# A change to a kernel

A Trainium2 kernel in raw Bass. Each change is traced through the code before it is run; then its result is given, and at the end why.

## The inputs

From the reference program:

~~~python
kernel_name = 'mk_seq_preln_d2_jaxref_r8_c55f4f'
~~~

The reference program's inputs, by name, type and shape:

~~~text
L0_attn_x: float32 [4, 1024, 128]
L0_attn_Wq: float32 [128, 128]
L0_attn_bq: float32 [128]
L0_attn_Wk: float32 [128, 128]
L0_attn_bk: float32 [128]
L0_attn_Wv: float32 [128, 128]
L0_attn_bv: float32 [128]
L0_attn_Wo: float32 [128, 128]
L0_attn_bo: float32 [128]
L0_ffn_W1: float32 [8, 128, 512]
L0_ffn_b1: float32 [8, 512]
L0_ffn_W2: float32 [8, 512, 128]
L0_ffn_b2: float32 [8, 128]
L0_ffn_Wr: float32 [128, 8]
L0_ffn_br: float32 [8]
L0_ffn_gamma: float32 [128]
L0_ffn_beta: float32 [128]
L1_attn_W_qkv: float32 [384, 128]
L1_attn_b_qkv: float32 [384]
L1_attn_W_out: float32 [128, 128]
L1_attn_b_out: float32 [128]
L1_ffn_gate_w: float32 [8, 128]
L1_ffn_w_gate: float32 [8, 128, 176]
L1_ffn_w_up: float32 [8, 128, 176]
L1_ffn_w_down: float32 [8, 176, 128]
L1_ffn_sw_gate: float32 [128, 352]
L1_ffn_sw_up: float32 [128, 352]
L1_ffn_sw_down: float32 [352, 128]
~~~

## The kernel

This version passes the check below. Parts that the changes do not touch are left out, as marked.

~~~python
from contextlib import ExitStack
import numpy as np
import concourse.bass as bass
from concourse import mybir
ALU = mybir.AluOpType
ACT = mybir.ActivationFunctionType
AX = mybir.AxisListType.X
F32 = mybir.dt.float32
BF16 = mybir.dt.bfloat16
I32 = mybir.dt.int32
U32 = mybir.dt.uint32
P = 128
B, SEQ, D = 4, 1024, 128
H, HD = 16, 8
TOK = B * SEQ
NT = TOK // P
IB = SEQ // P
CT = 4
CW = CT * P
NCH = TOK // CW
CB = NCH // B
SPLIT = 3
TERMS = SPLIT * SPLIT
STACK = TERMS * HD
LN_EPS = 1e-5
# ... lines 26 to 28 left out
KEEP = int(SEQ * 0.3)
QSCALE1 = 2.0 ** -34
SCALE1 = float(D) ** -0.5 / QSCALE1
SGN_KEEP = float(2 * KEEP - SEQ)
MISS = 1.0 - SGN_KEEP
Z_KEEP = 0.5250
PDF_KEEP = 0.41
ROUNDS = KEEP // 8
SIDE = 0.5
GONE = -1.0e30
def tile_slots(eng, iters, tiles, tail, slot):
    for h in range(tiles):
        slot(0, h)
    with eng.Fori(1, iters) as it:
        for h in range(tiles):
            slot(it, h)
    for h in range(tail):
        slot(iters, h)
def lagged(it, h, lag, tiles, total):
    n = it * tiles + (h - lag)
    if isinstance(it, int) and not 0 <= n < total:
        return None
    return n
def pool_copy(pool, k, dst, src):
    return pool.tensor_tensor(dst, src, k.ones[:, 0:1].broadcast_to([P, src.shape[-1]]), ALU.mult)
class Core:
    pass
def build(nc, inp, out):
    k = Core()
    with ExitStack() as ctx:
        def sb(name, shape, dt=F32):
            return ctx.enter_context(nc.sbuf_tensor(name, shape, dt))
        k.q_parts = nc.dram_tensor("q_parts", (SPLIT, B * D, SEQ), BF16, kind="Internal").ap()
        k.k_parts = nc.dram_tensor("k_parts", (SPLIT, B * D, SEQ), BF16, kind="Internal").ap()
        k.v_rows = [nc.dram_tensor("v_rows", (TOK, D), F32, kind="Internal").ap(),
                    nc.dram_tensor("v_ones", (TOK, H * (HD + 1)), F32, kind="Internal").ap()]
        k.route_w = nc.dram_tensor("route_w", (B, 2), F32, kind="Internal").ap()
        k.route_i = nc.dram_tensor("route_i", (B, 2), U32, kind="Internal").ap()
# ... lines 67 to 86 left out
        with ExitStack() as part:
            project(nc, k, 0, None)
            ctxT = part.enter_context(nc.sbuf_tensor("ctxT", [P, B * H // 4, SEQ], F32))
# ... lines 90 to 92 left out
        with ExitStack() as part:
            stats = [part.enter_context(nc.sbuf_tensor(f"search{i}", [P, NT * H], F32)) for i in range(3)]
            project(nc, k, 1, stats)
            ctx_all = part.enter_context(nc.sbuf_tensor("ctx1", [P, NT, D], F32))
# ... lines 97 to 99 left out
def setup(nc, k, inp):
    freed = []
    with ExitStack() as ctx:
        def sem(name):
            freed.append(nc.alloc_semaphore(name))
            return freed[-1]
        raw = ctx.enter_context(nc.sbuf_tensor("raw_w", [P, 4, D], F32))
        raw_b1 = ctx.enter_context(nc.sbuf_tensor("raw_b1", [E0 * FC0, P], F32))
        raw_gate = ctx.enter_context(nc.sbuf_tensor("raw_gate", [E1, D], F32))
        turned = ctx.enter_context(nc.psum_tensor("turned", [P, 4, D], F32))
        turned_g = ctx.enter_context(nc.psum_tensor("turned_g", [P, E1 + E0 * FC0], F32))
# ... lines 111 to 127 left out
        def _(sp):
            for b in range(B):
                sp.dma_start(k.x[:, b * IB:(b + 1) * IB, :], xv[:, b * IB:(b + 1) * IB, :]).then_inc(loaded, 16)
            for dst, src in loads:
                sp.dma_start(dst, src).then_inc(loaded, 16)
            sp.wait_ge(cleared, 8)
            for j in range(4):
                sp.dma_start(k.wo_lanes[32 * j:32 * j + HD, :, :],
                             inp["L0_attn_Wo"].rearrange("(g j c) n -> j c g n", j=4, c=HD)[j]).then_inc(loaded, 16)
# ... lines 137 to 165 left out
        def _(pe):
            pe.wait_ge(loaded, 16 * (B + len(loads) + 4))
            pe.wait_ge(made, 8)
            for s in range(4):
                pe.transpose(turned[:, s, :], raw[:, s, :], k.ident[:, :])
            pe.transpose(turned_g[:, 0:E1], raw_gate[:, :], k.ident[0:E1, 0:E1])
            pe.transpose(turned_g[:, E1:], raw_b1[:, :], k.ident[0:E0 * FC0, 0:E0 * FC0]).then_inc(pe_done, 1)
        @block.vector
        def _(dve):
            dve.wait_ge(pe_done, 1)
            for s, w in enumerate((k.wq[1], k.wk[1], k.wv[1], k.wo[1])):
                dve.tensor_copy(w[:, :], turned[:, s, :])
            dve.tensor_copy(k.gateT[:, :], turned_g[:, 0:E1])
            dve.tensor_copy(k.b1T[:, :], turned_g[:, E1:])
            dve.tensor_scalar(k.bq[1][:, :], k.bq[1][:, :], QSCALE1, None, ALU.mult).then_inc(kept, 1)
            dve.wait_ge(kept, 1)
    nc.clear_and_free_semaphores(freed)
    nc.all_engine_barrier()
def project(nc, k, layer, search):
    lead = layer == 1
    with ExitStack() as ctx:
        def sem(name):
            return ctx.enter_context(nc.semaphore(f"p{layer}_{name}"))
        def sb(name, shape, dt=F32):
            return ctx.enter_context(nc.sbuf_tensor(f"p{layer}_{name}", shape, dt))
        def ps(name, shape):
            return ctx.enter_context(nc.psum_tensor(f"p{layer}_{name}", shape, F32))
        def pair(make, name, *a):
            return [make(f"{name}{c}", *a) for c in range(CB)]
        VB = 1 if lead else CB
# ... lines 196 to 198 left out
        SPLITS = SPLIT
# ... lines 200 to 209 left out
        if lead:
# ... lines 211 to 218 left out
            COV_V, COV_P = 9, 4
# ... lines 220 to 250 left out
            def normalize(n, c):
                for t in range(CT):
                    tile = n * CT + t
                    dve.tensor_scalar(xn[c][:, t, 0:D], k_tile(k.x, tile), mean[:, bass.ds(tile, 1)],
                                      rstd[:, bass.ds(tile, 1)], ALU.subtract, ALU.mult).then_inc(xn_s, 1)
# ... lines 256 to 435 left out
def attention0(nc, k, ctxT):
    G = 4
    ITERS = B * (H // G)
    A = [(i, j, lo, min(lo + CW, (i + 1) * P)) for i in range(IB - 1, -1, -1) for lo in range(0, (i + 1) * P, CW) for j in range(G)]
    GROUPS = [(hf, kb, max(hf * CW, kb * P), (hf + 1) * CW) for hf in range(2) for kb in range((hf + 1) * IB // 2)]
    NA, NG = len(A), len(GROUPS)
    NB_ = G * NG
    FIRST_HALF = (IB // 2)
    AHEAD = NA + NA // 2
    assert NA == NB_
    with ExitStack() as ctx:
        def sem(name):
            return ctx.enter_context(nc.semaphore(f"a0_{name}"))
        def sb(name, shape, dt=F32):
            return ctx.enter_context(nc.sbuf_tensor(f"a0_{name}", shape, dt))
# ... lines 451 to 457 left out
        S = [ctx.enter_context(nc.psum_tensor(f"a0_S{i}", [P, CW], F32)) for i in range(3)]
        ST = [ctx.enter_context(nc.psum_tensor(f"a0_ST{i}", [P, CW], F32)) for i in range(2)]
        O = [ctx.enter_context(nc.psum_tensor(f"a0_O{i}", [P, CW], F32)) for i in range(2)]
        extra = ctx.enter_context(nc.psum_tensor("a0_extra", [P, CW], F32))
# ... lines 462 to 479 left out
        def max_piece(it, p):
            if it is None:
                n = AHEAD + p
                return n // NA, n % NA, n
            x, r = (it + 1, p + NA // 2) if p < NA // 2 else (it + 2, p - NA // 2)
            return (None, None, None) if isinstance(it, int) and x >= ITERS else (x, r, it * NB_ + (AHEAD + p))
        def live(it):
            return it is not None and not (isinstance(it, int) and it >= ITERS)
        def topped(it, p, at):
            if it is None:
                return 0 if p == at - NA else None
            if p != at or (isinstance(it, int) and it + 1 >= ITERS):
                return None
            return it + 1
        before = lambda it: None if it is None or (isinstance(it, int) and it == 0) else it - 1
        half = lambda x: (x % 3) * (G * SEQ)
        TOPAT, TURNAT = NA // 2, NA // 2 + 2
        PV_LAG = G + 2
        COPY0, DEN0, RDEN0 = G * FIRST_HALF + 4, G * FIRST_HALF + 18, G * FIRST_HALF + 20
        COPY1, DEN1, RDEN1 = 4, 8, 10
        RSTEPS = 8
        @block.sync
        def _(sp):
            def load(x):
                for u in range(SPLIT):
                    for y in range(SPLIT):
                        rows = slice((u * SPLIT + y) * HD, (u * SPLIT + y + 1) * HD)
                        for dst, src, s in ((qs, k.q_parts, u), (ks, k.k_parts, y)):
                            sp.dma_start(dst[rows, bass.ds(half(x), G * SEQ)].rearrange("d (g t) -> d g t", g=G),
                                         src[s, bass.ds(x * G * HD, G * HD), :].rearrange("(g d) t -> d g t", d=HD)).then_inc(kq_in, 16)
            def load_v(x):
                sp.dma_start(vst[:, bass.ds(x % 2, 1), :, :].rearrange("p o i c -> p (o i) c"),
                             k.v_rows[0][bass.ds((x // 4) * SEQ, SEQ), bass.ds((x % 4) * (G * HD), G * HD)].rearrange("(i p) c -> p i c", p=P)).then_inc(v_in, 16)
            def store_max(x):
                sp.wait_ge(part_s, 4 * x + 4)
                for s in range(SPLIT):
                    sp.dma_start(qs[STACK + s:STACK + s + 1, bass.ds(half(x), G * SEQ)].rearrange("o (c q) -> o c q", q=P),
                                 parts[:, s, :]).then_inc(max_in, 16)
            def step(it):
                more = not (isinstance(it, int) and it + 2 >= ITERS)
                if more:
                    sp.wait_ge(score_s, NA * it + (AHEAD + 1))
                    load(it + 2)
                if not (isinstance(it, int) and it + 1 >= ITERS):
                    sp.wait_ge(vx_s, 2 * it + 1)
                    load_v(it + 1)
                    store_max(it + 1)
# ... lines 527 to 539 left out
        def _(pe):
            def slot(it, p):
# ... lines 542 to 554 left out
                if live(it):
                    hf, kb, lo, hi = GROUPS[p // G]
                    j = p % G
                    if p == 0:
                        pe.wait_ge(max_in, 16 * SPLIT * (it + 1))
                    if not (isinstance(it, int) and it == 0 and p < 2):
                        pe.wait_ge(e_done, it * NB_ + (p - 1))
                    diag = lo == kb * P
# ... lines 563 to 568 left out
                if live(xv) and (p - PV_LAG) % G == 0:
# ... lines 570 to 574 left out
                    if hf == 1 and kb == IB // 2:
                        pe.wait_ge(vx_s, 2 * xv + 2)
                    if gi in (0, FIRST_HALF) and not (isinstance(xv, int) and xv == 0):
                        pe.wait_ge(oc, 2 * xv - (1 if gi == 0 else 0))
                    for j in range(G):
# ... lines 580 to 587 left out
                if x is not None:
                    pe.wait_ge(top_s, x + 1)
                    if not (isinstance(x, int) and x < 2):
                        pe.wait_ge(rden_s, 2 * x - 2)
                    elif x == 1:
                        pe.wait_ge(part_s, 4 * x)
                    pe.transpose(extra[0:G * IB, 0:P], top[:, :], k.ident[:, :]).then_inc(turn_s, 1)
                if p == DEN0 and live(it):
                    pe.wait_ge(oc, 2 * it + 1)
                    if isinstance(it, int) and it + 1 >= ITERS:
                        pe.wait_ge(rden_s, 2 * it)
                    else:
# ... lines 600 to 603 left out
        def _(act):
            def slot(it, p):
                if live(it):
                    hf, kb, lo, hi = GROUPS[p // G]
                    gi = p // G
                    act.wait_ge(sturn_s, it * NB_ + (p + 1))
                    if p % G == 0 and not (isinstance(it, int) and it == 0 and gi < 4):
                        act.wait_ge(pv, it * NG + (gi - 3))
                    act.activation(eT[:, gi % 4, p % G, 0:hi - lo], ST[p % 2][:, 0:hi - lo], ACT.Exp, scale=SCALE0).then_inc(e_done, 1)
# ... lines 613 to 618 left out
        def _(pool):
            vxv = vx[:, :, :].rearrange("p i (j c) -> p i j c", c=32)
            def copy_v(x, part):
                src = vst[:, bass.ds(x % 2, 1), part * IB // 2:(part + 1) * IB // 2, :].rearrange("p o i c -> p (o i) c")
                pool.tensor_copy(vxv[:, part * IB // 2:(part + 1) * IB // 2, :, 0:HD],
                                 src.rearrange("p i (j d) -> p i j d", d=HD)).then_inc(vx_s, 1)
            def normalize(x, hf):
                pool.wait_ge(rden_s, 2 * x + hf + 1)
                pool.tensor_tensor(ctxT[:, bass.ds(x, 1), hf * CW:(hf + 1) * CW].rearrange("p o t -> p (o t)"),
                                   num[:, hf, :], rden[:, hf, :], ALU.mult).then_inc(ctx_s, 1)
            def step(it):
                first = isinstance(it, int) and it == 0
                if not first:
                    pool.wait_ge(pv, NG * it)
                    copy_v(it, 1)
                    normalize(it - 1, 1)
                normalize(it, 0)
                if not (isinstance(it, int) and it + 1 >= ITERS):
                    pool.wait_ge(v_in, 16 * it + 32)
                    pool.wait_ge(pv, NG * it + 8)
                    copy_v(it + 1, 0)
# ... lines 640 to 653 left out
        def _(dve):
# ... lines 655 to 657 left out
            def slot(it, p):
                x = topped(it, p, TOPAT)
                if x is not None:
                    dve.wait_ge(max_s, NA * x + NA)
                    if not (isinstance(x, int) and x == 0):
                        dve.wait_ge(turn_s, x)
                    dve.tensor_tensor(top[:, :], mx[:, 0, :], mx[:, 1, :], ALU.max).then_inc(top_s, 1)
# ... lines 665 to 673 left out
                if x is not None:
                    dve.wait_ge(turn_s, x + 1)
                    if not (isinstance(x, int) and x == 0):
                        dve.wait_ge(max_in, 16 * SPLIT * x)
                    dve.tensor_scalar(parts[:, 0, :], turned, -1.0, None, ALU.mult).then_inc(part_s, 1)
# ... lines 679 to 690 left out
                for at, hf, y in ((COPY1, 1, before(it)), (COPY0, 0, it)):
                    if p == at and live(y):
                        dve.wait_ge(pv, NG * y + (FIRST_HALF if hf == 0 else NG))
                        if not (isinstance(y, int) and y == 0):
                            dve.wait_ge(ctx_s, 2 * y + hf)
                        dve.tensor_copy(num[:, hf, :], O[hf][:, :]).then_inc(oc, 1)
# ... lines 697 to 705 left out
def out_project0(nc, k, ctxT):
    G = H // 4
    with ExitStack() as ctx:
        def sem(name):
            return ctx.enter_context(nc.semaphore(f"o0_{name}"))
        cT = [ctx.enter_context(nc.sbuf_tensor(f"o0_cT{c}", [P, G, CW], F32)) for c in range(CB)]
        y_ps = [ctx.enter_context(nc.psum_tensor(f"o0_y{c}", [P, CT, D], F32)) for c in range(CB)]
# ... lines 713 to 715 left out
        def _(pool):
            for n in range(NCH):
                x = k.x[:, n * CT:(n + 1) * CT, :]
                pool.tensor_tensor(x, x, k.bo_all[0][:, :].rearrange("p (o d) -> p o d", o=1).broadcast_to([P, CT, D]), ALU.add).then_inc(bias_s, 1)
        @block.scalar
        def _(act):
            with act.Fori(0, B) as b:
                for c in range(CB):
                    n = b * CB + c
                    act.wait_ge(y_s, n + 1)
                    act.activation(cT[c][:, :, :], ctxT[:, bass.ds(b * G, G), c * CW:(c + 1) * CW], ACT.Copy).then_inc(cT_s, 1)
        @block.tensor
        def _(pe):
            for c in range(CB):
                pe.nop().then_inc(y_s, 1)
            with pe.Fori(0, B) as b:
                for c in range(CB):
                    n = b * CB + c
                    pe.wait_ge(cT_s, n + 1)
                    pe.wait_ge(x_s, n + 1)
                    for t in range(CT):
                        for g in range(G):
                            mm = pe.matmul(y_ps[c][:, t, :], cT[c][:, g, t * P:(t + 1) * P], k.wo_lanes[:, g, :], start=(g == 0), stop=(g == G - 1))
                    mm.then_inc(y_s, 1)
        @block.vector
        def _(dve):
            for c in range(CB):
                dve.nop().then_inc(x_s, 1)
            with dve.Fori(0, B) as b:
                for c in range(CB):
                    n = b * CB + c
                    dve.wait_ge(bias_s, n + 1)
                    dve.wait_ge(y_s, n + CB + 1)
                    at = bass.ds(n * CT, CT)
                    dve.tensor_tensor(k.x[:, at, :], y_ps[c][:, :, :], k.x[:, at, :], ALU.add).then_inc(x_s, 1)
def out_project(nc, k, layer, ctx_all):
    with ExitStack() as ctx:
        def sem(name):
            return ctx.enter_context(nc.semaphore(f"o{layer}_{name}"))
        def sb(name, shape, dt=F32):
            return [ctx.enter_context(nc.sbuf_tensor(f"o{layer}_{name}{c}", shape, dt)) for c in range(CB)]
        def ps(name, shape):
            return [ctx.enter_context(nc.psum_tensor(f"o{layer}_{name}{c}", shape, F32)) for c in range(CB)]
# ... lines 759 to 763 left out
        def _(pool):
            with pool.Fori(0, B) as b:
                for c in range(CB):
                    n = b * CB + c
                    pool.wait_ge(turned, n + 1)
                    pool.tensor_copy(c_in[c][:, :, :], ctx_all[:, bass.ds(n * CT, CT), :]).then_inc(c_s, 1)
                    x = k.x[:, bass.ds(n * CT, CT), :]
                    pool.tensor_tensor(x, x, k.bo_all[layer][:, :].rearrange("p (o d) -> p o d", o=1).broadcast_to([P, CT, D]), ALU.add).then_inc(bias_s, 1)
# ... lines 772 to 792 left out
        def _(act):
            for c in range(CB):
                act.nop().then_inc(cT_s, 1)
            with act.Fori(0, B) as b:
                for c in range(CB):
                    n = b * CB + c
                    act.wait_ge(turned, CB + n + 1)
                    act.wait_ge(y_s, n + 1)
                    act.activation(cT[c][:, :], cT_ps[c][:, :], ACT.Copy).then_inc(cT_s, 1)
        @block.vector
        def _(dve):
            for c in range(CB):
                dve.nop().then_inc(x_s, 1)
            with dve.Fori(0, B) as b:
                for c in range(CB):
                    n = b * CB + c
                    dve.wait_ge(bias_s, n + 1)
                    dve.wait_ge(y_s, CB + n + 1)
                    at = bass.ds(n * CT, CT)
                    dve.tensor_tensor(k.x[:, at, :], y_ps[c][:, :, :], k.x[:, at, :], ALU.add).then_inc(x_s, 1)
def attention1(nc, k, search, ctx_all):
    QD, QUADS = H // 4, NT * H // 4
    ITERS, TOTAL = NT, NT * H
    first, step, base1 = search
    SEGS, WINDOW = 4, 16
    SW = SEQ // SEGS
    ROWS = STACK + SPLIT
    AWAY = -2.0 ** 40
    MASKS, RING = 4, 8
    with ExitStack() as ctx:
        def sem(name):
            return ctx.enter_context(nc.semaphore(f"a1_{name}"))
        def sb(name, shape, dt=F32):
            return ctx.enter_context(nc.sbuf_tensor(f"a1_{name}", shape, dt))
# ... lines 827 to 831 left out
        thr1 = sb("thr1", [P, H])
        z = sb("z", [P, RING, SEQ])
        zmax, negmax, left = sb("zmax", [P, H]), sb("negmax", [P, H]), sb("left", [P, H])
        parts, flip = sb("parts", [P, 2, 32], BF16), sb("flip", [P, 2, 32], BF16)
# ... lines 836 to 850 left out
        mask = sb("mask", [P, MASKS, SEQ], BF16)
        eT = sb("eT", [P, RING, SEQ])
        rden = sb("rden", [P, H])
        oT = sb("oT", [P, 2, P])
        S = [ctx.enter_context(nc.psum_tensor(f"a1_S{i}", [P, SEQ], F32)) for i in range(2)]
        ST = ctx.enter_context(nc.psum_tensor("a1_ST", [P, SEQ], F32))
        O = ctx.enter_context(nc.psum_tensor("a1_O", [P, P], F32))
        OT = ctx.enter_context(nc.psum_tensor("a1_OT", [P, 256], F32))
        FL = OT[0:1, 192:196]
# ... lines 860 to 866 left out
        flag_p, flag_v, gap_s = sem("flag_p"), sem("flag_v"), sem("gap")
        mask_s, turned = sem("mask"), sem("turned")
        pv, oc, ot, rd, normed = sem("pv"), sem("o_copied"), sem("o_turned"), sem("rden"), sem("normed")
        block = ctx.enter_context(nc.Block())
        C2, TOPL, SORT, HIT, FLAG, PICK = 1, 2, 3, 4, 4, 8
        TURN, PVL, OCL, OTL, NL = 9, 11, 13, 14, 15
        FLAG_P = FLAG + 1
        SORTS, PART_STEPS = 3, 5
        PV_PARTS = ((0, 3), (3, 6), (6, IB))
# ... lines 876 to 881 left out
            def load_q(it):
                at, b, i = (it % 2) * H * P, it // IB, it % IB
                for x, y, rows in terms:
                    sp.dma_start(qs[rows, at:at + H * P].rearrange("d (h t) -> d h t", h=H),
                                 k.q_parts[x, b * D:(b + 1) * D, i * P:(i + 1) * P].rearrange("(h d) t -> d h t", d=HD)).then_inc(q_in, 16)
            def load_k(b, g):
                at = b * D + g * 4 * HD
                for x, y, rows in terms:
                    sp.dma_start(ks[rows, g * 4 * SEQ:(g + 1) * 4 * SEQ].rearrange("d (h t) -> d h t", h=4),
                                 k.k_parts[y, at:at + 4 * HD, :].rearrange("(h d) t -> d h t", d=HD)).then_inc(k_in[g], 16)
            def load_v(b):
                sp.dma_start(v[:, :, :], k.v_rows[1][b * SEQ:(b + 1) * SEQ, :].rearrange("(i p) c -> p i c", p=P)).then_inc(v_in, 16)
            def store_max(q):
                sp.wait_ge(flip_s, q + 1)
                if q > 0:
                    sp.wait_ge(top_in, 16 * 4 * q)
                at = ((q // QD) % 2) * H * P + (q % QD) * 4 * P
                rows = qs[STACK:ROWS, at:at + 4 * P].rearrange("s (h g r) -> s h g r", h=4, g=4)
                for g in range(4):
                    sp.dma_start(rows[:, :, g, :], flip[32 * g:32 * g + 4 * SPLIT, q % 2, :]).then_inc(top_in, 16)
# ... lines 902 to 939 left out
        def _(pe):
# ... lines 941 to 943 left out
            def slot(it, h):
                n = lagged(it, h, 0, H, TOTAL)
                if n is not None:
                    if h == 0:
                        pe.wait_ge(q_in, 16 * TERMS * (it + 1))
                    if h % 4 == 0:
                        pe.wait_ge(k_in[h // 4], 16 * TERMS * (it // IB + 1))
                    if not (isinstance(it, int) and n < 2):
                        pe.wait_ge(z_s, n - 1)
                    qa = qs[0:STACK, bass.ds((it % 2) * H * P + h * P, P)]
# ... lines 954 to 956 left out
                for piece, (kb0, kb1) in enumerate(PV_PARTS):
# ... lines 958 to 961 left out
                    if piece == 0:
                        pe.wait_ge(e_done, nth(it, h, lag) + 1)
                        if not (isinstance(it, int) and nth(it, h, lag) == 3):
                            pe.wait_ge(oc, quad(it, h, lag))
                        if h0 == 0:
                            pe.wait_ge(v_in, 16 * ((it if h >= lag else it - 1) // IB + 1))
                    for kb in range(kb0, kb1):
                        for j in range(4):
                            head = slice((h0 + j) * (HD + 1), (h0 + j + 1) * (HD + 1))
                            mm = pe.matmul(O[32 * j:32 * j + HD + 1, :], v[:, kb, head], eT[:, h0 % RING + j, kb * P:(kb + 1) * P],
                                           start=(kb == 0), stop=(kb == IB - 1))
                    if kb1 == IB:
                        mm.then_inc(pv, 1)
                if lagged(it, h, FLAG_P, H, TOTAL) is not None and ends(h, FLAG_P):
                    q, h0 = quad(it, h, FLAG_P), (h - FLAG_P - 3) % H
                    pe.wait_ge(bad_s, q + 1)
                    if not (isinstance(it, int) and q == 0):
                        pe.wait_ge(flag_v, q)
                    pe.matmul(FL, k.ones[:, 0:1], twice[:, h0:h0 + 4], start=True, stop=False)
                    pe.matmul(FL, k.ones[:, 0:1], hidden[:, h0:h0 + 4], start=False, stop=True).then_inc(flag_p, 1)
                if lagged(it, h, OTL, H, TOTAL) is not None and ends(h, OTL):
                    q = quad(it, h, OTL)
                    pe.wait_ge(oc, q + 1)
                    if not (isinstance(it, int) and q == 0):
                        pe.wait_ge(normed, q + 1)
                    latest = it * QD + (h - 1 - FLAG_P) // 4 + 1
                    pe.wait_ge(flag_v, min(latest, QUADS) if isinstance(it, int) else latest)
                    pe.transpose(OT[:, 0:P], oT[:, ((h - OTL) // 4) % 2, :], k.ident[:, :]).then_inc(ot, 1)
                if lagged(it, h, TURN, H, TOTAL) is not None:
                    l, hl = nth(it, h, TURN), (h - TURN) % H
                    own = it % 2 if h >= TURN else (it + 1) % 2
                    pe.wait_ge(mask_s, l + 1)
                    pe.wait_ge(e_done, l)
                    if hl % 4 == 0:
                        pe.wait_ge(top_in, 16 * 4 * (it * QD + (h - TURN) // 4 + 1))
                    if isinstance(l, int) and l == 0:
                        pe.wait_ge(ones_in, 16)
                    qa = qs[:, bass.ds(own * H * P + hl * P, P)]
# ... lines 1000 to 1006 left out
        def _(act):
            act.wait_ge(pool_const, 3)
            def slot(it, h):
# ... lines 1010 to 1015 left out
                if lagged(it, h, C2, H, TOTAL) is not None:
                    l, hl = nth(it, h, C2), (h - C2) % H
                    act.wait_ge(z_s, l + 1)
                    if not (isinstance(it, int) and l == 0):
                        act.wait_ge(cnt2, l)
                    act.activation(signs[:, 2, :], z[:, hl % RING, :], ACT.Sign, bias=tiny[:, :],
                                   accum_out=sgn[1][:, hl:hl + 1]).then_inc(cnt2, 1)
                if n is not None:
# ... lines 1024 to 1032 left out
                if lagged(it, h, TURN, H, TOTAL) is not None:
                    l, hl = nth(it, h, TURN), (h - TURN) % H
                    act.wait_ge(turned, l + 1)
                    if not (isinstance(it, int) and l < RING):
                        act.wait_ge(pv, it * QD + (h - TURN) // 4)
                    act.activation(eT[:, hl % RING, :], ST[:, :], ACT.Exp, scale=SCALE1).then_inc(e_done, 1)
                if lagged(it, h, OCL, H, TOTAL) is not None and ends(h, OCL):
                    q = quad(it, h, OCL)
                    act.wait_ge(pv, q + 2)
                    if not (isinstance(it, int) and q < 2):
                        act.wait_ge(ot, q)
                    act.activation(oT[:, ((h - OCL) // 4) % 2, :], O[:, :], ACT.Copy).then_inc(oc, 1)
            tile_slots(act, ITERS, H, OCL + 1, slot)
        @block.gpsimd
        def _(pool):
            CUTL = HIT - C2 - 1
# ... lines 1049 to 1053 left out
            def split_max(it, h):
                q, four, ring = it * QD + h // 4, slice(h - 3, h + 1), (h // 4) % 2
                done = q * PART_STEPS
                pool.tensor_tensor(negmax[:, four], thr1[:, four], zmax[:, four], ALU.subtract).then_inc(part_s, 1)
                if not (isinstance(it, int) and q < 2):
                    pool.wait_ge(flip_s, q - 1)
                pool.wait_ge(part_s, done + 1)
# ... lines 1061 to 1067 left out
            def slot(it, h):
                n = lagged(it, h, 0, H, TOTAL)
                one = slice(h, h + 1)
                if n is not None:
# ... lines 1072 to 1077 left out
                    pool.wait_ge(side_s, n + 1)
                    if not (isinstance(it, int) and n < 2):
                        pool.wait_ge(top_s, n - 1)
                    pool.tensor_tensor(near[:, h % 2, :].bitcast(I32), side[:, one].bitcast(I32).broadcast_to([P, SEQ]),
                                       z[:, h % RING, :].bitcast(I32), ALU.subtract).then_inc(near_s, 1)
                    pool.wait_ge(shifted_s, n + 1)
                    pool.tensor_tensor(rank[:, one], sgn[1][:, one], shifted[:, one], ALU.mult).then_inc(rank_s, 1)
# ... lines 1085 to 1093 left out
        def _(dve):
# ... lines 1095 to 1120 left out
            def general(j, h0, q):
                flag = dve.value_load(flags[0:1, bass.ds(j, 1)].bitcast(I32), min_val=0, max_val=2 ** 31 - 1)
                zj = z[:, bass.ds(h0 % RING + j, 1), :].rearrange("p o s -> p (o s)")
                with dve.If(flag > 0):
                    dve.wait_ge(cut_s, q + 1)
                    at = cut[:, bass.ds(h0 + j, 1)]
                    dve.tensor_scalar(work[:, :], zj, at, None, ALU.is_gt, ALU.add, accum_out=more[:, :])
                    dve.tensor_scalar(tied[:, :], zj, at, None, ALU.is_equal, ALU.add, accum_out=ties[:, :])
                    dve.drain()
                    dve.tensor_scalar(lack[:, :], more[:, :], -1.0, float(KEEP), ALU.mult, ALU.add)
                    dve.drain()
                    dve.tensor_scalar(last8[:, :], upto8[:, :], lack[:, :], 6.0, ALU.is_lt, ALU.mult)
                    dve.tensor_scalar(fit[:, 0:1], lack[:, :], 1.0, None, ALU.is_ge)
                    dve.drain()
                    dve.tensor_scalar(last8[:, :], last8[:, :], -5.0, None, ALU.add)
                    dve.scalar_tensor_tensor(fit[:, 1:2], lack[:, :], 8.0, fit[:, 0:1], ALU.is_le, ALU.mult)
                    dve.drain()
                    dve.match_replace(tied[:, :], last8[:, :], tied[:, :], 2.0)
                    dve.scalar_tensor_tensor(fit[:, 2:3], ties[:, :], lack[:, :], fit[:, 1:2], ALU.is_ge, ALU.mult)
                    dve.drain()
                    dve.scalar_tensor_tensor(work[:, :], tied[:, :], 2.0, work[:, :], ALU.is_equal, ALU.add)
                    dve.tensor_scalar(fail[:, 0:1], fit[:, 2:3], -1.0, 1.0, ALU.mult, ALU.add)
                    dve.drain()
                    dve.transpose(fail_t[:, :], fail[:, :])
                    dve.memset(flag_sum[:, :], 0.0)
                    dve.drain()
                    dve.tensor_reduce(failed[:, :], fail_t[:, :], AX, ALU.max)
                    dve.drain()
                    for g in range(P // 32):
                        still = dve.value_load(failed[32 * g:32 * g + 1, 0:1].bitcast(I32), min_val=0, max_val=2 ** 31 - 1)
                        with dve.If(still > 0):
                            dve.memset(flag_sum[:, :], 1.0)
                            dve.drain()
                    dve.drain()
                    still = dve.value_load(flag_sum[0:1, 0:1].bitcast(I32), min_val=0, max_val=2 ** 31 - 1)
                    with dve.If(still > 0):
                        selection(zj)
                    dve.tensor_copy(zj, work[:, :])
                    dve.tensor_copy(at, half[:, :])
                    dve.drain()
            def slot(it, h):
                has1, has2, has3, has4 = (lagged(it, h, lag, H, TOTAL) for lag in (C2, TOPL, SORT, HIT))
                at = lambda lag: (nth(it, h, lag), (h - lag) % H, slice((h - lag) % H, (h - lag) % H + 1))
                (l1, h1, one1), (l2, h2, _), (l3, h3, one3), (l4, h4, one4) = at(C2), at(TOPL), at(SORT), at(HIT)
                quarter = lambda g: near[:, h2 % 2, g * SW:(g + 1) * SW]
                found, mine, ranked = cand[:, h2 % 2, :], cand[:, h3 % 2, :], best[:, h3 % 2, :]
                picks = lagged(it, h, PICK, H, TOTAL) is not None
                lp, hp, onep = at(PICK)
                qp = it * QD + (h - PICK) // 4
                check = picks and hp % 4 == 0
                def make_mask():
                    dve.wait_ge(cut_s, qp + 1)
                    if not (isinstance(it, int) and lp < MASKS):
                        dve.wait_ge(turned, lp - (MASKS - 1))
                    dve.tensor_scalar(mask[:, hp % MASKS, :], z[:, hp % RING, :], cut[:, onep], AWAY,
                                      ALU.is_lt, ALU.mult).then_inc(mask_s, 1)
                if has1 is not None:
                    dve.wait_ge(thr1_s, l1 + 1)
                    dve.tensor_scalar(z[:, h1 % RING, :], S[h1 % 2][:, :], thr1[:, one1], None, ALU.add, ALU.max,
                                      accum_out=zmax[:, one1]).then_inc(z_s, 1)
                if has3 is not None:
                    dve.wait_ge(top_s, l3 + 1)
                if has2 is not None:
                    dve.wait_ge(near_s, l2 + 1)
                if check:
                    dve.wait_ge(flag_p, qp + 1)
                    dve.tensor_scalar(flags[:, :], FL, float(P), None, ALU.add, ALU.add, accum_out=flag_sum[:, :]).then_inc(flag_v, 1)
                elif picks:
                    make_mask()
                if has4 is not None:
                    dve.wait_ge(rank_s, l4 + 1)
                    dve.wait_ge(sort_s, SORTS * l4 + SORTS)
                    dve.scalar_tensor_tensor(hits[:, :], odd2[:, :], rank[:, one4], best[:, h4 % 2, :], ALU.is_equal, ALU.mult,
                                             accum_out=edge[:, one4]).then_inc(edge_s, 1)
                if has3 is not None:
                    dve.max(ranked[:, 0:8], mine).then_inc(sort_s, 1)
                if has2 is not None:
                    dve.max(found[:, 0:8], quarter(0))
                if check:
                    dve.wait_ge(flag_v, qp + 1)
                if has3 is not None:
                    dve.wait_ge(sort_s, SORTS * l3 + 1)
                if has4 is not None:
                    dve.wait_ge(edge_s, l4 + 1)
                    dve.tensor_scalar(matched[:, :], best[:, h4 % 2, :], edge[:, one4], None, ALU.is_equal, ALU.add,
                                      accum_out=same[:, one4]).then_inc(same_s, 1)
                if check:
                    total = dve.value_load(flag_sum[0:1, 0:1].bitcast(I32), min_val=0, max_val=2 ** 31 - 1)
                    with dve.If(total > 0):
                        with dve.Fori(0, 4) as j:
                            general(j, hp, qp)
                    make_mask()
                if has3 is not None:
                    dve.match_replace(rest[:, :], ranked[:, 0:8], mine, GONE).then_inc(sort_s, 1)
                if has2 is not None:
                    dve.max(found[:, 8:16], quarter(1))
                if has2 is not None:
                    dve.max(found[:, 16:24], quarter(2))
                if has3 is not None:
                    dve.wait_ge(sort_s, SORTS * l3 + 2)
                    dve.tensor_reduce(open_end[:, one3], mine.rearrange("p (g r) -> p g r", r=8)[:, :, 7], AX, ALU.max)
                    dve.max(ranked[:, 8:16], rest[:, :]).then_inc(sort_s, 1)
                if lagged(it, h, NL, H, TOTAL) is not None and ends(h, NL):
                    q, h0 = quad(it, h, NL), (h - NL - 3) % H
                    dve.wait_ge(ot, q + 2)
                    dve.reciprocal(rden[:, h0:h0 + 4], OT[:, 0:P].rearrange("p (j c) -> p j c", c=32)[:, :, HD]).then_inc(rd, 1)
                if lagged(it, h, TOPL, H, TOTAL) is not None and ends(h, TOPL):
                    q, ring = quad(it, h, TOPL), ((h - TOPL) // 4) % 2
                    dve.wait_ge(part_s, PART_STEPS * q + PART_STEPS)
                    if not (isinstance(it, int) and q < 2):
                        dve.wait_ge(top_in, 16 * 4 * (q - 1))
                    dve.transpose(flip[:, ring, :], parts[:, ring, :]).then_inc(flip_s, 1)
                if has2 is not None:
                    dve.max(found[:, 24:32], quarter(3)).then_inc(top_s, 1)
                if lagged(it, h, NL, H, TOTAL) is not None and ends(h, NL):
                    q, h0 = quad(it, h, NL), (h - NL - 3) % H
                    heads = OT[:, 0:P].rearrange("p (j c) -> p j c", c=32)
                    dve.wait_ge(rd, q + 1)
                    dst = ctx_all.rearrange("p t (g c) -> p (t g) c", g=QD)[:, bass.ds(q, 1), :].rearrange("p o (j d) -> p (o j) d", d=HD)
                    dve.tensor_tensor(dst, heads[:, :, 0:HD],
                                      rden[:, h0:h0 + 4].rearrange("p (j o) -> p j o", o=1).broadcast_to([P, 4, HD]),
                                      ALU.mult).then_inc(normed, 1)
            tile_slots(dve, ITERS, H, NL + 1, slot)
def experts0(nc, k, inp):
    with ExitStack() as ctx:
        def sem(name):
            return ctx.enter_context(nc.semaphore(f"f0_{name}"))
        def sb(name, shape, dt=F32):
            return ctx.enter_context(nc.sbuf_tensor(f"f0_{name}", shape, dt))
        xn = sb("xn", [P, NT, D])
        xT = sb("xT", [D, TOK])
        wr, br_row = sb("wr", [D, E0]), sb("br_row", [1, E0])
        gamma, beta = sb("gamma", [P, D]), sb("beta", [P, D])
        weight = sb("weight", [P, B, 2])
        expert = sb("expert", [1, 2 * B], U32)
        normalize_turn0(nc, k, xn, xT, wr, br_row, gamma, beta, inp)
        route0(nc, k, xn, wr, br_row, weight, expert)
        w1, w2 = sb("w1", [D, F0]), sb("w2", [P, FC0, D])
        b1, b2 = sb("b1", [P, FC0]), sb("b2", [1, D])
        hT = sb("hT", [P, FC0, SEQ])
        H_ps = [ctx.enter_context(nc.psum_tensor(f"f0_H{i}", [P, CW], F32)) for i in range(3)]
        Y_ps = [ctx.enter_context(nc.psum_tensor(f"f0_Y{i}", [P, CT, D], F32)) for i in range(CB)]
        w1_in, w2_in = sem("w1_in"), sem("w2_in")
        up, act_s, down, add_s = sem("up"), sem("gelu"), sem("down"), sem("add")
        UPS = FC0 * CB
        with nc.Block() as block:
            @block.sync
            def _(sp):
                with sp.Fori(0, 2 * B) as m:
                    ex = sp.value_load(expert[0:1, bass.ds(m, 1)], min_val=0, max_val=E0 - 1)
                    sp.wait_ge(up, UPS * m + 1)
                    sp.dma_start(w1[:, :], inp["L0_ffn_W1"][bass.ds(ex, 1), :, :].rearrange("o d f -> d (o f)")).then_inc(w1_in, 16)
                    sp.wait_ge(down, CB * m + 1)
                    sp.dma_start(w2[:, :, :], inp["L0_ffn_W2"][bass.ds(ex, 1), :, :].rearrange("o (c p) d -> p (o c) d", p=P)).then_inc(w2_in, 16)
                    sp.dma_start(b2[:, :], inp["L0_ffn_b2"][bass.ds(ex, 1), :]).then_inc(w2_in, 16)
            @block.tensor
            def _(pe):
                pe.nop().then_inc(up, 1)
                pe.nop().then_inc(down, 1)
                with pe.Fori(0, B) as b:
                    for s in range(2):
                        m = b * 2 + s
                        pe.wait_ge(w1_in, 16 * m + 16)
                        for u in range(UPS):
                            f, c = u // CB, u % CB
# ... lines 1286 to 1331 left out
def k_tile(x, n):
    return x[:, bass.ds(n, 1), :].rearrange("p o d -> p (o d)")
def normalize_turn0(nc, k, xn, xT, wr, br_row, gamma, beta, inp):
    with ExitStack() as ctx:
        def sem(name):
            return ctx.enter_context(nc.semaphore(f"n0_{name}"))
        def sb(name, shape, dt=F32):
            return ctx.enter_context(nc.sbuf_tensor(f"n0_{name}", shape, dt))
# ... lines 1340 to 1342 left out
        T_ps = [ctx.enter_context(nc.psum_tensor(f"n0_T{i}", [D, CW], F32)) for i in range(CB)]
# ... lines 1344 to 1348 left out
            def _(sp):
                row = lambda a: a.rearrange("(o n) -> o n", o=1)
                for dst, src in ((wr[:, :], inp["L0_ffn_Wr"]), (br_row[:, :], row(inp["L0_ffn_br"])),
                                 (gamma[:, :], row(inp["L0_ffn_gamma"]).broadcast_to([P, D])),
                                 (beta[:, :], row(inp["L0_ffn_beta"]).broadcast_to([P, D]))):
                    sp.dma_start(dst, src).then_inc(loaded, 16)
                sp.wait_ge(loaded, 64)
# ... lines 1356 to 1373 left out
            def _(pool):
                with pool.Fori(0, NCH) as n:
                    pool.wait_ge(st_s, n * CT + CT)
                    pool_copy(pool, k, xn[:, bass.ds(n * CT, CT), :].rearrange("p t d -> p (t d)"),
                              st[:, :, :].rearrange("p t d -> p (t d)")).then_inc(xn_s, 1)
            @block.tensor
            def _(pe):
                pe.nop().then_inc(turned, 1)
                with pe.Fori(0, B) as b:
                    for c in range(CB):
                        n = b * CB + c
                        pe.wait_ge(xn_s, n + 1)
                        pe.wait_ge(xT_s, b * CB + 1)
                        for t in range(CT):
                            mm = pe.transpose(T_ps[c][:, t * P:(t + 1) * P], st[:, t, :], k.ident[:, :])
                        mm.then_inc(turned, 1)
            @block.scalar
            def _(act):
                act.nop().then_inc(xT_s, 1)
                with act.Fori(0, B) as b:
                    for c in range(CB):
                        n = b * CB + c
                        act.wait_ge(var_s, n + 1)
                        act.activation(std[:, :], var[:, :], ACT.Sqrt).then_inc(std_s, 1)
                        act.wait_ge(turned, n + 2)
                        act.activation(xT[:, bass.ds(n * CW, CW)], T_ps[c][:, :], ACT.Copy).then_inc(xT_s, 1)
def route0(nc, k, xn, wr, br_row, weight, expert):
    with ExitStack() as ctx:
        def sem(name):
            return ctx.enter_context(nc.semaphore(f"r0_{name}"))
        def sb(name, shape, dt=F32):
            return ctx.enter_context(nc.sbuf_tensor(f"r0_{name}", shape, dt))
        mean_ps = ctx.enter_context(nc.psum_tensor("r0_mean_ps", [D, B], F32))
        log_ps = ctx.enter_context(nc.psum_tensor("r0_log_ps", [B, E0], F32))
# ... lines 1408 to 1414 left out
            def _(pe):
                for b in range(B):
                    for i in range(IB):
                        mm = pe.matmul(mean_ps[:, b:b + 1], xn[:, b * IB + i, :], k.ones[:, 0:1], start=(i == 0), stop=(i == IB - 1))
                mm.then_inc(mean_s, 1)
                pe.wait_ge(ev, 1)
                pe.matmul(log_ps[:, :], mean[:, :], wr[:, :], start=True, stop=False)
                pe.matmul(log_ps[:, :], k.ones[0:1, 0:B], br_row[:, :], start=False, stop=True).then_inc(log_s, 1)
# ... lines 1423 to 1444 left out
            def _(act):
                act.wait_ge(ev, 3)
                act.activation(ex[:, :], log_ps[:, :], ACT.Exp, bias=nmx[:, 0:1], accum_out=den[:, :]).then_inc(ea, 1)
                act.wait_ge(ev, 8)
                act.activation(e2[:, :], top[:, 0:2], ACT.Exp, bias=np1[:, 0:1], accum_out=s2[:, :]).then_inc(ea, 1)
            @block.sync
            def _(sp):
                sp.wait_ge(ev, 10)
                sp.dma_start(k.route_w, w2[:, :]).then_inc(out_s, 16)
                sp.dma_start(k.route_i, idx[:, 0:2]).then_inc(out_s, 16)
                sp.wait_ge(out_s, 32)
                sp.dma_start(weight[:, :, :].rearrange("p b s -> p (b s)"),
                             k.route_w.rearrange("(o b) s -> o (b s)", o=1).broadcast_to([P, 2 * B])).then_inc(in_s, 16)
                sp.dma_start(expert[:, :], k.route_i.rearrange("(o b) s -> o (b s)", o=1)).then_inc(in_s, 16)
                sp.wait_ge(in_s, 32)
def norm_add0(nc, k, y, gamma, beta):
    with ExitStack() as ctx:
        def sem(name):
            return ctx.enter_context(nc.semaphore(f"l0_{name}"))
        def sb(name, shape, dt=F32):
            return ctx.enter_context(nc.sbuf_tensor(f"l0_{name}", shape, dt))
# ... lines 1466 to 1495 left out
            def _(act):
                with act.Fori(0, NCH) as n:
                    act.wait_ge(var_s, n + 1)
                    act.activation(std[:, :], var[:, :], ACT.Sqrt).then_inc(std_s, 1)
def experts1(nc, k, inp, out):
    TOPK_SCALE = 2.5
    FE, FA = E1 * F1, E1 * F1 + FS
    NE, NP_ = FE // P, -(-FA // P)
    ROWS = [min(P, FA - i * P) for i in range(NP_)]
    LANES = 32 * SPLIT
    RINGS = 4
    assert FE % P == 0 and NP_ % 2 == 0 and CB * NP_ % RINGS == 0
    with ExitStack() as ctx:
        def sb(name, shape, dt=F32):
            return ctx.enter_context(nc.sbuf_tensor(f"f1_{name}", shape, dt))
        wg, wu, wd = sb("wg", [D, FA]), sb("wu", [D, FA]), sb("wd", [P, NP_, D])
        loaded = ctx.enter_context(nc.semaphore("f1_loaded"))
# ... lines 1513 to 1522 left out
        def sem(name):
            return ctx.enter_context(nc.semaphore(f"f1_{name}"))
# ... lines 1525 to 1527 left out
        ps = lambda name, shape: [ctx.enter_context(nc.psum_tensor(f"f1_{name}{i}", shape, F32)) for i in range(2)]
# ... lines 1529 to 1534 left out
            def _(sp):
                for c in range(CB):
                    sp.nop().then_inc(stored[c], 1)
                with sp.Fori(0, B) as b:
                    for c in range(CB):
                        n = b * CB + c
                        sp.wait_ge(add_s, CB + n + 1)
                        sp.dma_start(out_rows[:, bass.ds(n * CT, CT), :], acc[c][:, :, :]).then_inc(stored[c], 16)
                for c in range(CB):
                    sp.wait_ge(stored[c], 16 * B + 1)
# ... lines 1545 to 1553 left out
                        def project_piece(i):
                            cols = slice(i * P, i * P + ROWS[i])
                            pe.wait_ge(prod, n * NP_ + i + 1)
                            pe.matmul(G_ps[i % 2][0:ROWS[i], :], wg[:, cols], x, start=True, stop=True)
                            mm = pe.matmul(U_ps[i % 2][0:ROWS[i], :], wu[:, cols], x, start=True, stop=True)
                            if i < NE:
                                mm = pe.matmul(W_ps[i % 2][:, :], owner[:, cols], weight[:, bass.ds(n * CW, CW)], start=True, stop=True)
                            mm.then_inc(up, 1)
                        def sum_piece(i):
                            pe.wait_ge(prod, n * NP_ + i + 3)
                            if i == 0:
                                pe.wait_ge(add_s, n + 1)
                            for t in range(CT):
                                mm = pe.matmul(Y_ps[c][:, t, :], gT[0:ROWS[i], (c * NP_ + i) % RINGS, t * P:(t + 1) * P],
                                               wd[0:ROWS[i], i, :], start=(i == 0 and t == 0), stop=(i == NP_ - 1 and t == CT - 1))
                            mm.then_inc(down, 1)
# ... lines 1570 to 1576 left out
            def _(act):
                with act.Fori(0, NCH) as n:
                    for i in range(NP_):
                        act.wait_ge(up, n * NP_ + i + 1)
                        act.wait_ge(prod, n * NP_ + i + 1)
                        act.activation(gate[0:ROWS[i], i % 2, :], G_ps[i % 2][0:ROWS[i], :], ACT.Silu).then_inc(silu, 1)
# ... lines 1583 to 1604 left out
def route1(nc, k, xT, weight, owner, loads, loaded, topk_scale):
    LANES = 32 * SPLIT
    with ExitStack() as ctx:
        def sem(name):
            return ctx.enter_context(nc.semaphore(f"r1_{name}"))
        def sb(name, shape, dt=F32):
            return ctx.enter_context(nc.sbuf_tensor(f"r1_{name}", shape, dt))
        def pair(make, name, *a):
            return [make(f"{name}{c}", *a) for c in range(CB)]
        def ps(name, shape):
            return ctx.enter_context(nc.psum_tensor(f"r1_{name}", shape, F32))
# ... lines 1616 to 1626 left out
        STEPS = 26
        with nc.Block() as block:
            @block.sync
            def _(sp):
                for dst, src in loads:
                    sp.dma_start(dst, src).then_inc(loaded, 16)
# ... lines 1633 to 1731 left out
                def step(ins):
                    done[0] += 1
                    ins.then_inc(rv, 1)
                    dve.wait_ge(rv, done[0])
                def largest(m, sel, src):
                    step(dve.tensor_reduce(m[:, :], src[:, :, :], AX, ALU.max))
                    step(dve.tensor_tensor(eq[:, :, :], src[:, :, :], wide(m), ALU.is_equal))
                    step(dve.tensor_tensor(eq[:, :, :], eq[:, :, :], lanes, ALU.mult))
                    step(dve.tensor_reduce(key[:, :], eq[:, :, :], AX, ALU.max))
                    step(dve.tensor_tensor(sel[:, :, :], eq[:, :, :], wide(key), ALU.is_equal))
# ... lines 1742 to 1764 left out
_OUTPUT = (B, SEQ, D)
def kernel(**inputs):
    import concourse.bacc as bacc
    from concourse.bass_utils import run_bass_kernel_spmd
    nc = bacc.Bacc("TRN2", target_bir_lowering=False, num_devices=1)
    arrays, handles = {}, {}
    for name, a in inputs.items():
        a = np.ascontiguousarray(a)
        arrays[name] = a
        handles[name] = nc.dram_tensor(name, a.shape, mybir.dt.from_np(a.dtype), kind="ExternalInput").ap()
    out = nc.dram_tensor("result", _OUTPUT, F32, kind="ExternalOutput").ap()
    build(nc, handles, out)
    return run_bass_kernel_spmd(nc, [arrays], core_ids=[0]).results[0]["result"]
~~~

## The check

Each version is built for the chip and then run in the instruction-level simulator with its race detector on. The run must end, and the outputs must be finite and agree with the reference within bounds. A version can fail by a data race, a semaphore race, a deadlock, NaN or inf, wrong values, a read of memory that it has not written, or a refusal by the build. The simulator fills memory that was never written with NaN and refuses most reads of bytes that still belong to an earlier tile.

## Change 1, to the kernel above

~~~diff
--- before.py
+++ after.py
@@ -1175,6 +1175,8 @@
                     dve.tensor_scalar(mask[:, hp % MASKS, :], z[:, hp % RING, :], cut[:, onep], AWAY,
                                       ALU.is_lt, ALU.mult).then_inc(mask_s, 1)
                 if has1 is not None:
+                    if h1 % 4 == 0 and not (isinstance(it, int) and l1 < RING):
+                        dve.wait_ge(mask_s, l1 - RING + 1)
                     dve.wait_ge(thr1_s, l1 + 1)
                     dve.tensor_scalar(z[:, h1 % RING, :], S[h1 % 2][:, :], thr1[:, one1], None, ALU.add, ALU.max,
                                       accum_out=zmax[:, one1]).then_inc(z_s, 1)
@@ -1209,7 +1211,6 @@
                     with dve.If(total > 0):
                         with dve.Fori(0, 4) as j:
                             general(j, hp, qp)
-                    make_mask()
                 if has3 is not None:
                     dve.match_replace(rest[:, :], ranked[:, 0:8], mine, GONE).then_inc(sort_s, 1)
                 if has2 is not None:
@@ -1230,6 +1231,8 @@
                     if not (isinstance(it, int) and q < 2):
                         dve.wait_ge(top_in, 16 * 4 * (q - 1))
                     dve.transpose(flip[:, ring, :], parts[:, ring, :]).then_inc(flip_s, 1)
+                if check:
+                    make_mask()
                 if has2 is not None:
                     dve.max(found[:, 24:32], quarter(3)).then_inc(top_s, 1)
                 if lagged(it, h, NL, H, TOTAL) is not None and ends(h, NL):
~~~

### Trace

1. The diff, hunk by hunk.
- Hunk 1: before the `z` write in DVE `slot`, it adds `dve.wait_ge(mask_s, l1 - RING + 1)` when `h1 % 4 == 0`, skipped for static `l1 < RING`. It touches semaphore `mask_s` and the `z` ring (8 deep).
- Hunk 2: removes `make_mask()` from the end of the second `if check:` block, ahead of `match_replace`.
- Hunk 3: puts `if check: make_mask()` after the `flip` transpose and before `dve.max(found[:, 24:32], quarter(3))`. It touches `mask`, `z`, `cut`, and the waits on `cut_s` and `turned`.

2. Which slots are affected? With `PICK = 8`, `hp = (h - 8) % 16`, so `check` holds at h % 4 == 0. With `C2 = 1`, `h1 % 4 == 0` means h % 4 == 1, the slot right after a check slot. Slot h=8 of it=0 masks head 0; slot h=9 writes `z` for l1 = 8 into `z[:, 0, :]`, the ring place that mask just read. The distance is exactly one ring turn.

3. Does the new wait cover that reuse? At h=9, it=0: l1 = 8, wait `mask_s >= 1`, met by head 0's mask. At h=13: l1 = 12, wait `>= 5`; masks 0..4 come from slots 8..12. For it=1, h=1: l1 = 16, wait `>= 9`; head 8 is masked at it=1, h=0. A middle trip, it=30, h=5: l1 = 484 exceeds no formula limit, but ITERS must be settled: NT = 4096/128 = 32, so TOTAL = 512 and it=30 is legal; the wait is `>= 477`, and head 476 is masked at h=4 (480+4-8 = 476). The last is it=31, h=13: l1 = 508, wait `>= 501`, head 500 from slot 12. Each count names exactly the mask that read the place, so the write-after-read is closed by the completion of that mask.

4. Can the new wait hang? The awaited mask always stands earlier on the same DVE queue, in the preceding slot, so its own waits have already been passed when the new wait is reached. The skipped cases l1 = 0 and 4 precede any reuse. In the tail (it = 32), only h=0 has `has1`, with h1 = 15, so no wait is issued there. No cycle arises.

5. Does the later place of the mask hang another engine? It crosses `match_replace`, `max` of quarters 1 and 2, the wait `sort_s >= SORTS * l3 + 2`, `tensor_reduce`, and `max(ranked[:, 8:16])`. That wait is met by `match_replace`, a DVE instruction just before. The NL block runs at `ends(h, NL)`; the definition of `ends` is left out, but `h0 = (h - NL - 3) % H` in steps of four implies h % 4 == 2, and the TOPL block h % 4 == 1, neither a check slot. So no wait on another engine is crossed. The mask still waits `turned >= lp - 3`, PE work for head lp-4, reached in PE slot h-3, as before. PE's `mask_s >= l + 1` for that head comes one slot later. Closed.

6. Does the mask still see corrected data? `general` ends with `tensor_copy(zj, work)`, `tensor_copy(at, half)` and `dve.drain()`; the mask follows it in program order. Between them nothing printed writes `z` or `cut`. Pool writing `cut` for a head 16 later needs `edge_s` work from slots well past this one. The Pool lines for `cut` are partly left out, and no earlier trigger is printed.

7. Did the removed mask separate a producer from its reader? `match_replace` reads `ranked[:, 0:8]` behind `sort_s >= SORTS * l3 + 1`, and `mine` behind `top_s`. The Trainium skill warns that the drain between Vector instructions does not make a read-after-write safe, but these pairs hold completion waits. `rest` to `max(ranked[:, 8:16])` is likewise held by `SORTS * l3 + 2`. Does `near` lose cover? Pool reuses it on `top_s`, still raised by quarter 3, the last of the four reads.

8. Semaphore order: one mask per slot, increments only from DVE, heads in order, whether early (non-check) or late (check). A non-check mask at slot h+1 comes after the check mask at slot h. `mask[:, hp % MASKS]` keeps its `turned` guard. Operands of the instruction are unchanged and nothing is allocated, so no legality or space question opens.

9. Weighing: the riskiest access is the `z` write at h % 4 == 1, now closely behind a late mask read of the same ring place; `dve.wait_ge(mask_s, l1 - RING + 1)` closes it with the exact count. No fault remains in the printed lines; the forecast is a pass, with a small residue for `ends` and `cut` lines left out.

Verdict before the run: it passes the check (chance of passing: 93 in 100).

### Result

The version passed the check.

## Why change 1 passed

A near version failed with a data race:

~~~text
RaceCondition: Single-core race (core 0)
WRITE(a1_z) without proper synchronization with prior op READ(a1_z) which is DVE instruction #1942, but this WRITE is only synchronized with DVE instructions through #1936.
Prior Instruction I-9737 : DVE TensorScalarPtr wait:S[a1_cut]>=1 out=[dt.bfloat16@a1_mask_set:[[4096, 128], [1, 1024]]] in=[dt.float32@a1_z_set:[[8192, 128], [1, 1024]], dt.float32@a1_cut_set:[[16, 128], [1, 1]], -1099511627776] op0=AluOpType.is_lt reverse0=False op1=AluOpType.mult reverse1=False apply_transpose=False is_tensor_scalar_addr=False is_scalar_tensor_tensor=False is_tensor_tensor_scan=False negate_second_output=False  update:S[a1_mask]++1
[cut]
~~~

From that version to this one:

~~~diff
--- before.py
+++ after.py
@@ -1176,4 +1176,6 @@
                                       ALU.is_lt, ALU.mult).then_inc(mask_s, 1)
                 if has1 is not None:
+                    if h1 % 4 == 0 and not (isinstance(it, int) and l1 < RING):
+                        dve.wait_ge(mask_s, l1 - RING + 1)
                     dve.wait_ge(thr1_s, l1 + 1)
                     dve.tensor_scalar(z[:, h1 % RING, :], S[h1 % 2][:, :], thr1[:, one1], None, ALU.add, ALU.max,
@@ -1230,8 +1232,8 @@
                         dve.wait_ge(top_in, 16 * 4 * (q - 1))
                     dve.transpose(flip[:, ring, :], parts[:, ring, :]).then_inc(flip_s, 1)
+                if check:
+                    make_mask()
                 if has2 is not None:
                     dve.max(found[:, 24:32], quarter(3)).then_inc(top_s, 1)
-                if check:
-                    make_mask()
                 if lagged(it, h, NL, H, TOTAL) is not None and ends(h, NL):
                     q, h0 = quad(it, h, NL), (h - NL - 3) % H
~~~

At check slots the late mask read of `z` is followed in the very next slot by the `z` write for the head `RING` later. For l1 = 8 that is `z[:, 0, :]`, which head 0's mask reads at h = 8. `dve.wait_ge(mask_s, l1 - RING + 1)`, here `mask_s >= 1`, keeps it right by waiting for that mask's completion.

In the passing kernel before the change, `make_mask()` stood before `match_replace`. The later `dve.wait_ge(sort_s, SORTS * l3 + 2)` then waited on an instruction issued after the mask, so it covered the mask too.

The near version issues the mask after quarter 3, behind that wait, and has no `mask_s` wait. Its message names a write of `a1_z` against the mask read #1942, synchronized only through #1936. Counting back from the mask over quarter 3, `max(ranked[:, 8:16])`, `tensor_reduce` and quarters 2 and 1 makes #1936 likely `match_replace`. `wait:S[a1_cut]>=1` places the read in the first quad, so the writer is likely l1 = 8.

The deciding rule comes from the message: queue order alone does not order the write after the read. The mask's move before quarter 3 adds no printed wait between the two; that move without the new wait is not run.

On a chip. No chip run of this version is shown, and a pass in the simulator leaves that open.

The trace in hindsight. The forecast was right. Steps 2 and 3 decided it: the ring reuse one slot later and the exact count. Recounted, l1 = 8, 12, 16, 484 and 508 give waits 1, 5, 9, 477 and 501, each naming the mask of head l1 - 8.

Step 1 is false in "the end of the second `if check:` block": the removed `make_mask()` ended the third, after the `flag_p` and `flag_v` blocks. No conclusion hung on it.

The trace did not name `sort_s >= SORTS * l3 + 2` as the wait that had covered the old place. Step 5 rested on the left-out `ends`, and step 6 on left-out Pool lines for `cut`; the pass settles both doubts for the simulator only. No second fault was named.

To carry over. When a Vector read of a ring buffer is moved later in its slot, find the completion wait that had covered it before the next write of that ring place. If the read now lies behind that wait, check for another wait that covers it before that write, on the read's own increment with a count naming that exact read, as here, or on that of a Vector compute instruction issued after it (not a `nop`), or for an explicit drain.
